# A change to a kernel

A Trainium2 kernel in Tile for eight cores. Each change is traced through the code before it is run; then its result is given, and at the end why.

## The inputs

From the reference program:

~~~python
kernel_name = 'mk_vit_tower_cls_d1_tok_img768_r4_ffe6b0'
~~~

The reference program's inputs, by name, type and shape, before any split over the cores:

~~~text
x: bfloat16 [8, 3, 128, 128]
cls_tok: bfloat16 [1, 1, 192]
L0_tok_W: bfloat16 [768, 192]
L0_tok_b: bfloat16 [192]
L0_tok_positions: bfloat16 [1, 192, 14, 14]
L0_tok_cls_embedding: bfloat16 [1, 1, 192]
L0_attn_Wqr: bfloat16 [192, 192]
L0_attn_Wqi: bfloat16 [192, 192]
L0_attn_Wkr: bfloat16 [192, 192]
L0_attn_Wki: bfloat16 [192, 192]
L0_attn_Wv: bfloat16 [192, 192]
L0_ffn_attn_q: bfloat16 [4, 192, 768]
L0_ffn_attn_k: bfloat16 [4, 192, 768]
L0_ffn_attn_v: bfloat16 [4, 192, 768]
L0_ffn_attn_o: bfloat16 [4, 768, 192]
L0_ffn_ffn_wi: bfloat16 [4, 192, 768]
L0_ffn_ffn_wo: bfloat16 [4, 768, 192]
L0_ffn_ln1: bfloat16 [4, 192]
L0_ffn_ln2: bfloat16 [4, 192]
L0_ffn_ln_f: bfloat16 [192]
L0_ffn_rel_emb: bfloat16 [32, 12]
L0_ffn_gate_w: bfloat16 [2, 192, 8]
L0_ffn_moe_w1: bfloat16 [2, 8, 192, 768]
L0_ffn_moe_w2: bfloat16 [2, 8, 768, 192]
~~~

## The kernel

This version passes the check below.

~~~python
import ml_dtypes
import numpy as np
import concourse.bass as bass
from concourse import mybir
BF = mybir.dt.bfloat16
F32 = mybir.dt.float32
AF = mybir.ActivationFunctionType
OP = mybir.AluOpType
AX = mybir.AxisListType
ET = mybir.EngineType
N = 66
D = 192
H = 12
L = 4
E = 8
FF = 768
NEG_BUCKETS = [0, 1, 2, 3, 4, 5, 6, 7, 8, 8, 8, 8, 9, 9, 9, 9, 10, 10, 10, 10, 10, 10, 10] + [11] * 9 + [12] * 14 + [13] * 18 + [14] * 2
POS_BUCKETS = [0] + [b + 16 for b in NEG_BUCKETS[1:]]
def input_shard_spec():
    return {"x": (("core_a", "core_b", "hbm"), None, None, None)}
def _consts():
    oh = np.zeros((32, 262), np.float32)
    for i in range(131):
        d = i - 65
        b = POS_BUCKETS[d] if d >= 0 else NEG_BUCKETS[-d]
        oh[b, i] = 1.0
        oh[b, 131 + 130 - i] = 1.0
    c = np.zeros((128, 268), np.float32)
    c[:, 0:128] = np.eye(128)
    for j in range(N):
        c[j, 128 + N - 1 - j] = 1.0
    c[0, 194] = 1.0
    c[1, 195] = 1.0
    c[2, 196 : 194 + N] = 1.0
    c[0:N, 260:268] = np.arange(8)
    return c.astype(ml_dtypes.bfloat16), oh.astype(ml_dtypes.bfloat16)
def kernel(tc, ins, outs):
    nc = tc.nc
    out = outs[0]
    cst_np, oh_np = _consts()
    cst_d = nc.inline_tensor(cst_np, name="cst")
    oh_d = nc.inline_tensor(oh_np, name="oh")
    idf_d = nc.inline_tensor(np.eye(96, 128, dtype=np.float32), name="idf")
    scr = nc.dram_tensor("bias_scr", [12, 262], BF)
    with (
        tc.tile_pool(name="w", bufs=1) as wp,
        tc.tile_pool(name="lw", bufs=3) as lwp,
        tc.tile_pool(name="mw", bufs=8) as mwp,
        tc.tile_pool(name="sb", bufs=2) as sp,
        tc.tile_pool(name="ph", bufs=1, space=bass.MemoryType.PSUM) as php,
        tc.tile_pool(name="pa", bufs=7, space=bass.MemoryType.PSUM) as pap,
    ):
        with tc.manual_schedule(engines={ET.PE, ET.Activation, ET.DVE, ET.Pool, ET.SP}):
            mine = _body(tc, nc, ins, scr, cst_d, oh_d, idf_d, wp, lwp, mwp, sp, php, pap)
        every = mwp.tile([33, 8, 2 * D], BF, name="every", tag="w1")
        with tc.collective(replica_groups=[list(range(8))], shared_outs=[every[:]], sems=1) as cc:
            (recv,) = cc.sems
            inc = cc.remote_dma_broadcast_einops(every[:], mine[:], remote_sem=recv, repeat="R p f -> S p R f")
            cc.wait_inc(recv, inc, acquire=[every[:]])
        nc.sync.dma_start(out=out[:, :, :].rearrange("r (p s) f -> p r (s f)", s=2), in_=every[:])
def _body(tc, nc, ins, scr, cst_d, oh_d, idf_d, wp, lwp, mwp, sp, php, pap):
    V, S, G, T = nc.vector, nc.scalar, nc.gpsimd, nc.tensor
    def ps(shape, dt=F32):
        return pap.tile(shape, dt, name="pa", tag="pa")
    def wt(shape, name, dt=BF):
        return wp.tile(shape, dt, name=name)
    def st(shape, name, dt=F32):
        return sp.tile(shape, dt, name=name, tag=name)
    def mm(o, lhsT, rhs, start=False, stop=True):
        T.matmul(o, lhsT, rhs, start=start, stop=stop, skip_group_check=True)
    x2 = lwp.tile([96, 2, FF], BF, name="x2", tag="wv")[:].rearrange("p a b -> p (a b)")
    xin = ins["x"]
    def load_x(r, c, eng):
        eng.dma_start(
            out=x2[r * 48 + c * 16 : r * 48 + (c + 1) * 16, 8 - 8 * r : 1032 - 8 * r].rearrange("p (a w) -> p a w", a=8),
            in_=xin[0, c, :, :].rearrange("(a i) w -> i a w", i=16),
        )
    wtok_t = wt([96, 8 * D + 32], "wtok")
    wtok = wtok_t[:, 0 : 8 * D].rearrange("p (j d) -> p j d", d=D)
    wtv = ins["L0_tok_W"][:, :].rearrange("(p r j) d -> r p j d", j=8, r=2)
    cst = wt([128, 268], "cst_sb")
    posf = wt([96, 2, 14, 14], "posf")
    rows = wt([3, D], "rows")
    relb = wt([32, H], "relb")
    oh = wt([32, 262], "oh_sb")
    lnr = wt([9, D], "lnr")
    idf = wt([96, 128], "idf_sb", F32)
    aw = {nm: wt([96, 2, D], "aw" + nm) for nm in ("Wqr", "Wqi", "Wkr", "Wki", "Wv")}
    def load_aw(nm, eng):
        eng.dma_start(out=aw[nm][:], in_=ins["L0_attn_" + nm][:, :].rearrange("(c p) d -> p c d", p=96))
    nc.sync.dma_start(out=wtok[0:48], in_=wtv[0])
    nc.scalar.dma_start(out=wtok[48:96], in_=wtv[1])
    for c, e0_, e1_ in ((2, G, G), (0, nc.sync, nc.scalar), (1, nc.sync, nc.scalar)):
        load_x(0, c, e0_)
        load_x(1, c, e1_)
    G.dma_start(out=posf[:], in_=ins["L0_tok_positions"][0].rearrange("(c p) a b -> p c a b", p=96))
    nc.sync.dma_start(out=cst[:], in_=cst_d[:])
    load_aw("Wkr", nc.scalar)
    load_aw("Wqr", nc.sync)
    load_aw("Wki", nc.sync)
    load_aw("Wqi", nc.sync)
    load_aw("Wv", nc.sync)
    S.preload_act_table_set("natural_log_exp_and_others")
    G.dma_start(out=rows[0:1, :], in_=ins["cls_tok"][0, :, :])
    G.dma_start(out=rows[1:2, :], in_=ins["L0_tok_cls_embedding"][0, :, :])
    G.dma_start(out=rows[2:3, :], in_=ins["L0_tok_b"][:].unsqueeze(0))
    G.dma_start(out=relb[:], in_=ins["L0_ffn_rel_emb"][:, :])
    G.dma_start(out=oh[:], in_=oh_d[:])
    G.dma_start(out=lnr[0:4, :], in_=ins["L0_ffn_ln1"][:, :])
    G.dma_start(out=lnr[4:8, :], in_=ins["L0_ffn_ln2"][:, :])
    G.dma_start(out=lnr[8:9, :], in_=ins["L0_ffn_ln_f"][:].unsqueeze(0))
    gw = {}
    def late_loads():
        G.dma_start(out=idf[:], in_=idf_d[:])
        for m in range(2):
            gw[2 * m + 1] = wt([96, 2, E], f"gw{m}")
            G.dma_start(out=gw[2 * m + 1][:], in_=ins["L0_ffn_gate_w"][m].rearrange("(c p) e -> p c e", p=96))
    wq, wk, wv, wo, wi, wf = [], [], [], [], [], []
    w1, w2 = {}, {}
    biasR = wt([N, H, N], "biasR")
    biasT = wt([N, H, N], "biasT")
    tb = wt([12, 262], "tb")
    def padded(pool, name, tag, n):
        t = pool.tile([128, n + 32], BF, name=name, tag=tag)
        G.memset(t[:, n : n + 32], 0.0)
        return t
    def load_layer(l):
        for lst, nm, key in ((wq, "wq", "attn_q"), (wk, "wk", "attn_k"), (wv, "wv", "attn_v")):
            t = lwp.tile([96, 2, FF], BF, name=f"{nm}{l}", tag=nm)
            nc.sync.dma_start(out=t[:], in_=ins["L0_ffn_" + key][l].rearrange("(c p) f -> p c f", p=96))
            lst.append(t)
        t = padded(lwp, f"wo{l}", "wo", 6 * D)
        nc.sync.dma_start(out=t[:, 0 : 6 * D].rearrange("p (t d) -> p t d", d=D), in_=ins["L0_ffn_attn_o"][l].rearrange("(t p) d -> p t d", p=128))
        wo.append(t)
        if l == 0:
            nc.sync.dma_start(out=scr[:, :], in_=tb[:])
        t = lwp.tile([96, 2, FF], BF, name=f"wi{l}", tag="wi")
        nc.sync.dma_start(out=t[:], in_=ins["L0_ffn_ffn_wi"][l].rearrange("(c p) f -> p c f", p=96))
        wi.append(t)
        t = padded(lwp, f"wf{l}", "wf", 6 * D)
        nc.sync.dma_start(out=t[:, 0 : 6 * D].rearrange("p (t x) -> p t x", t=3), in_=ins["L0_ffn_ffn_wo"][l].rearrange("(t p s) d -> p t (s d)", p=128, s=2))
        wf.append(t)
        if l == 0:
            scr_t = scr[:, :].tensor
            nc.sync.dma_start(out=biasR[:], in_=bass.AP(scr_t, 0, [[1, N], [262, H], [1, N]]))
            nc.sync.dma_start(out=biasT[:], in_=bass.AP(scr_t, 131, [[1, N], [262, H], [1, N]]))
    def load_moe(l):
        m = l // 2
        w1[l], w2[l] = [], []
        for e in range(0, E, 2):
            a = mwp.tile([96, 2, 2, FF], BF, name=f"w1_{m}_{e}", tag="w1")
            b = padded(mwp, f"w2_{m}_{e}", "w2", 12 * D)
            nc.sync.dma_start(out=a[:], in_=ins["L0_ffn_moe_w1"][m, e : e + 2].rearrange("e (c p) f -> p e c f", p=96))
            nc.sync.dma_start(out=b[:, 0 : 12 * D].rearrange("p (e t x) -> p e t x", e=2, t=3), in_=ins["L0_ffn_moe_w2"][m, e : e + 2].rearrange("e (t p s) d -> p e t (s d)", p=128, s=2))
            w1[l] += [a[:, 0], a[:, 1]]
            w2[l] += [b[:, 0 : 6 * D + 32], b[:, 6 * D : 12 * D + 32]]
    ident = cst[:, 0:128]
    i66 = cst[0:N, 0:N]
    i96 = cst[0:96, 0:96]
    anti = cst[0:N, 128 : 128 + N]
    sel = cst[0:3, 194 : 194 + N]
    ones_t = wt([128, 512], "ones")
    V.memset(ones_t[:], 1.0)
    ones = ones_t[0:96, 0:128]
    def bank():
        return ps([128, 512])
    def warm(n, t=None):
        t = t or bank()
        for _ in range(n):
            T.matmul(t[:], ones_t[:, 0:128], ones_t[:], start=True, stop=True)
    epst = {}
    for e_ in (1e-5, 1e-6, 1e-11):
        t = wt([128, 1], f"eps{len(epst)}", F32)
        V.memset(t[:], e_)
        epst[e_] = t
    kbd4 = wt([128, 3, 4, N], "kbd4")
    V.memset(kbd4[:], 0.0)
    vm = wt([N, 2, 672], "vm")
    V.memset(vm[:], 0.0)
    V.memset(wtok_t[:, 8 * D :], 0.0)
    ob = wt([N, 672], "ob")
    kbd = [wt([128, 6, 2, N], f"kbd{i}") for i in range(2)]
    vbd = [wt([N, 6, 2, 128], f"vbd{i}") for i in range(2)]
    e01 = wt([N, 2, 128], "e01")
    def late_consts():
        G.memset(ob[:], 0.0)
        G.memset(ob[:].rearrange("p (i w) -> p i w", w=112)[:, :, 0:16], 1.0)
        for i in range(2):
            G.memset(kbd[i][:], 0.0)
            G.memset(vbd[i][:], 0.0)
        G.memset(e01[:], 0.0)
        G.memset(e01[:, 0, 0:64], 1.0)
        G.memset(e01[:, 1, 64:128], 1.0)
    posc = wt([96, 2, 14, 8], "posc")
    pcv = posc[:].rearrange("p c a (b g) -> p (c a) b g", g=4)
    pfv = posf[:].rearrange("p c a (b g) -> p (c a) b g", g=7)
    V.tensor_copy(out=pcv[:, :, :, 0:1], in_=pfv[:, :, :, 0:1])
    V.tensor_copy(out=pcv[:, :, :, 1:4], in_=pfv[:, :, :, 1:6:2])
    wQ1 = wt([96, 2, H, 32], "wQ1")
    wQ2 = wt([96, 2, H, 32], "wQ2")
    wK1 = wt([96, 2, H, 32], "wK1")
    wVT = wt([96, 2, D], "wVT")
    def transp(nm):
        tp = ps([96, 2, D], BF)
        for c in range(2):
            for o in range(2):
                T.transpose(tp[:, c, o * 96 : (o + 1) * 96], aw[nm][:, o, c * 96 : (c + 1) * 96], i96)
        return tp, tp[:].rearrange("p c (h d) -> p c h d", d=16)
    hT0_t = php.tile([128, 2, N], F32, name="hT", tag="hT")
    hT0 = hT0_t[0:96]
    warm(8)
    for j in range(8):
        for c in range(2):
            mm(hT0_t[:, c, 2:N], wtok_t[:, j * D + c * 96 : j * D + c * 96 + 128], x2[:, 8 + j : 8 + j + 1009 : 16], start=(j == 0 and c == 0))
    for c in range(2):
        pc = posc[:, c].rearrange("p (b a) g -> p b a g", a=7)
        ho = hT0[:, c, 2:N].rearrange("p (b a g) -> p b a g", a=4, g=8)
        mm(ho[:, :, 0, :], i96, pc[:, :, 0, :])
        mm(ho[:, :, 1:4, :], i96, pc[:, :, 1:6:2, :])
    for c in range(2):
        mm(hT0[:, c, :], rows[:, c * 96 : (c + 1) * 96], sel)
    def chain(ssum, parts, eps, scale, nm, cols=N):
        lg = st([parts, cols], "lg" + nm)
        S.activation(lg[:], ssum, AF.Ln, bias=epst[eps][0:parts, :], scale=scale)
        rs = st([parts, cols], "rs" + nm)
        S.activation(rs[:], lg[:], AF.Exp, scale=-0.5)
        return rs
    def mean_sub(hb, raw, dt, nm):
        ms = ps([128, N])
        for c in range(2):
            mm(ms[:], ones, hb[:, c, :], start=(c == 0))
        hc = st([96, 2, N], "hc" + nm, dt)
        V.scalar_tensor_tensor(hc[:], ms[0:96, :].unsqueeze(1).to_broadcast([96, 2, N]), -1.0 / D, raw[:], op0=OP.mult, op1=OP.add)
        return hc
    def sumsq(sq):
        ss = ps([128, N])
        for c in range(2):
            mm(ss[:], ones, sq[:, c, :], start=(c == 0))
        return ss
    sqp = wt([96, 2, 128], "sqp")
    V.memset(sqp[:], 0.0)
    def sums(sq_, with_col):
        ss = ps([128, N + 1])
        for c in range(2):
            mm(ss[:, 0:N], ones, sq_[:, c, 0:N], start=(c == 0))
        if with_col:
            for c in range(2):
                mm(ss[:, N : N + 1], sq_[:, c, :], ones[:, 0:1])
        return ss
    raw0 = sp.tile([96, 2, N], F32, name="raw0", tag="raw0", bufs=1)
    hb = st([96, 2, N], "hb", BF)
    V.tensor_copy(out=hb[:], in_=hT0)
    S.copy(raw0[:], hT0)
    _, tkr = transp("Wkr")
    V.tensor_copy(out=wK1[:, :, :, 0:16], in_=tkr)
    _, tqr = transp("Wqr")
    hcb = mean_sub(hb, raw0, BF, "a")
    S.activation(sqp[:, :, 0:N], hcb[:], AF.Square)
    _, tki = transp("Wki")
    S.mul(wQ2[:, :, :, 16:32], tqr, -1.0)
    V.tensor_copy(out=wQ1[:, :, :, 0:16], in_=tqr)
    _, tqi = transp("Wqi")
    ss = sums(sqp, True)
    V.tensor_copy(out=wK1[:, :, :, 16:32], in_=tki)
    V.tensor_copy(out=wQ1[:, :, :, 16:32], in_=tqi)
    G.tensor_copy(out=wQ2[:, :, :, 0:16], in_=wQ1[:, :, :, 16:32])
    rs1 = chain(ss[:], 128, 1e-5, 1.0 / D, "m", N + 1)
    rs, rsc = rs1[:, 0:N], rs1[0:N, N : N + 1]
    tb_ps = ps([12, 262])
    T.matmul(tb_ps[:], relb[:], oh[:], start=True, stop=True)
    def proj(w, t, c):
        return w[:, c].rearrange("p h d -> p (h d)")[:, t * 128 : (t + 1) * 128]
    k1p = ps([128, 3, N])
    for t in range(3):
        for c in range(2):
            mm(k1p[:, t, :], proj(wK1, t, c), hcb[:, c, :], start=(t == 0 and c == 0))
    S.copy(tb[:], tb_ps[:])
    for i in range(4):
        sl = slice(i * 32, (i + 1) * 32)
        V.tensor_tensor(kbd4[sl, :, i, :], k1p[sl, :, :], rs[sl, :].unsqueeze(1).to_broadcast([32, 3, N]), op=OP.mult)
    q12 = wt([128, 6, N], "q12")
    for i, w in enumerate((wQ1, wQ2)):
        qp_ = ps([128, 3, N])
        for t in range(3):
            for c in range(2):
                mm(qp_[:, t, :], proj(w, t, c), hcb[:, c, :], start=(t == 0 and c == 0))
        S.copy(q12[:, 3 * i : 3 * i + 3, :], qp_[:])
    load_layer(0)
    load_layer(1)
    load_moe(1)
    load_layer(2)
    late_loads()
    late_consts()
    tp, _ = transp("Wv")
    V.tensor_copy(out=wVT[:], in_=tp[:])
    lnw_f = wt([96, 2, 9], "lnw_f", F32)
    srp, sip, zt, szt = [], [], [], []
    parts = (((0, 0, 4), (1, 0, 2)), ((1, 2, 4), (2, 0, 4)))
    for g in range(2):
        pr = []
        for o in (0, 3):
            p_ = ps([N, 6, N])
            col = 0
            for t, a, b in parts[g]:
                mm(p_[:, col : col + b - a, :], q12[:, o + t, :], kbd4[:, t, a:b, :], start=(col == 0))
                col += b - a
            pr.append(p_)
        s1 = st([N, 6, N], "s1")
        S.activation(s1[:], pr[0][:], AF.Square, scale=rsc)
        s2 = st([N, 6, N], "s2")
        S.activation(s2[:], pr[1][:], AF.Square, scale=rsc)
        z = s1
        V.scalar_tensor_tensor(z[:].rearrange("p a b -> p (a b)"), s1[:].rearrange("p a b -> p (a b)"), 1.6e-17, s2[:].rearrange("p a b -> p (a b)"), op0=OP.max, op1=OP.add)
        zt.append((s1, s2))
        if g == 0:
            v0p = ps([N, D])
            for c in range(2):
                mm(v0p[:], hcb[:, c, :], wVT[:, c, :], start=(c == 0))
            for c in range(2):
                V.tensor_scalar_mul(
                    vm[:, c, :].rearrange("p (i w) -> p i w", w=112)[:, :, 0:16],
                    v0p[:, c * 96 : (c + 1) * 96].rearrange("p (i d) -> p i d", d=16),
                    rsc,
                )
    sds = []
    for g in range(2):
        sc, lz = zt[g]
        S.activation(lz[:], sc[:], AF.Ln, scale=0.0625)
        S.activation(sc[:], lz[:], AF.Exp, scale=0.5)
        mx = st([N, 6], "mx")
        V.tensor_reduce(mx[:], sc[:], axis=AX.X, op=OP.max)
        sd = st([N, 6, N], "sd", BF)
        V.tensor_tensor(sd[:], sc[:], mx[:].unsqueeze(2).to_broadcast([N, 6, N]), op=OP.subtract)
        sds.append(sd)
    wb = bank()
    warm(6, wb)
    lnp = ps([96, 2, 10], BF)
    for c in range(2):
        T.transpose(lnp[:, c, 0:9], lnr[:, c * 96 : (c + 1) * 96], ident[0:9, 0:9])
    V.tensor_copy(out=lnw_f[:], in_=lnp[:, :, 0:9])
    iota8 = wt([N, 8], "iota8", F32)
    V.tensor_copy(out=iota8[:], in_=cst[0:N, 260:268])
    h1 = wt([96, 2, N], "h1", F32)
    hb = st([96, 2, N], "hb", BF)
    tqs = []
    for g in range(2):
        tq = ps([N, 6, N], BF)
        for j in range(6):
            T.transpose(tq[:, j, :], sds[g][:, j, :], i66)
        tqs.append(tq)
        warm(1, wb)
    pts = []
    for g in range(2):
        pt = st([N, 6, N], "pt", BF)
        S.activation(pt[:], tqs[g][:], AF.Exp)
        pts.append(pt)
    for g in range(2):
        pt = pts[g]
        sm = ps([128, N])
        for j in range(6):
            mm(sm[:], ob[:, j * 96 : j * 96 + 128], pt[:, j, :], start=(j == 0))
        cx = ps([128, N])
        for j in range(6):
            mm(cx[:], vm[:, g, j * 96 : j * 96 + 128], pt[:, j, :], start=(j == 0))
        lg = st([96, N], "lg0")
        S.activation(lg[:], sm[0:96, :], AF.Ln)
        rc = st([96, N], "rc0")
        S.activation(rc[:], lg[:], AF.Exp, scale=-1.0)
        cn = st([96, N], "cn0")
        V.tensor_tensor(cn[:], cx[0:96, :], rc[:], op=OP.mult)
        V.tensor_tensor(hb[:, g, :], cn[:], raw0[:, g, :], op=OP.add)
        V.tensor_tensor(h1[:, g, :], cn[:], raw0[:, g, :], op=OP.add)
    warm(1, wb)
    hc = mean_sub(hb, h1, F32, "b")
    hT_t = php.tile([128, 2, N], F32, name="hT", tag="hT")
    hT = hT_t[0:96]
    hres = wt([96, 2, N], "hres", F32)
    def lnb(col):
        return lnw_f[:, :, col : col + 1].to_broadcast([96, 2, N])
    def bc(rs, n, parts=128):
        return rs[0:parts, :].unsqueeze(1).to_broadcast([parts, n, N])
    def up(w, nx, t, pst, n_, start):
        for c in range(2):
            mm(pst[:, n_, :], w[:, c, t * 128 : (t + 1) * 128], nx[:, c, :], start=(start and c == 0))
    def upf(w, nx, t, pst, n_, start):
        o = (t // 2) * 256 + t % 2
        for c in range(2):
            mm(pst[:, n_, :], w[:, c, o : o + 255 : 2], nx[:, c, :], start=(start and c == 0))
    def down(w, act, t, n_):
        for c in range(2):
            mm(hT_t[:, c, :], w[:, t * D + c * 96 : t * D + c * 96 + 128], act[:, n_, :])
    def downf(w, act, t, n_):
        for c in range(2):
            o = t * D + c * 96
            mm(hT_t[:, c, :], w[:, o : o + 128], act[:, n_, :])
    for l in range(L):
        src = hc[:] if l == 0 else hT
        kb, vb = kbd[l % 2], vbd[l % 2]
        sq = st([96, 2, N], "sq", BF)
        S.activation(sq[:], src, AF.Square)
        hw = st([96, 2, N], "hw", BF)
        V.tensor_tensor(hw[:], src, lnb(l), op=OP.mult)
        ss = ps([128, N])
        sps = [ps([N, 6, N]) for _ in range(2)]
        stp = [ps([N, 6, N]) for _ in range(2)]
        qk = [ps([128, 2, 3, N]) for _ in range(2)]
        for g in range(2):
            mm(sps[g][:], anti, biasR[:, g * 6 : (g + 1) * 6, :], start=True)
        for c in range(2):
            mm(ss[:], ones, sq[:, c, :], start=(c == 0))
        for t in range(3):
            up(wq[l], hw, t, qk[0][:, 0], t, t == 0)
        for t in range(3):
            up(wk[l], hw, t, qk[0][:, 1], t, False)
        for t in range(3):
            up(wq[l], hw, 3 + t, qk[1][:, 0], t, t == 0)
        if l == 0:
            rs = chain(ss[:], 128, 1e-11, (1.0 + 1e-6) / D, "")
            rln = chain(ss[0:96, :], 96, 1e-5, 1.0 / D, "n")
        else:
            rs = chain(ss[:], 128, 1e-6, 1.0 / D, "")
        nx = st([96, 2, N], "nx", BF)
        G.tensor_tensor(nx[:], hw[:], bc(rs, 2, 96), op=OP.mult)
        if l == 0:
            G.tensor_tensor(hres[:], hc[:], bc(rln, 2, 96), op=OP.mult)
        q = st([128, 6, N], "q", BF)
        V.tensor_tensor(q[:, 0:3, :], qk[0][:, 0], bc(rs, 3), op=OP.mult)
        for hh in range(2):
            hs = slice(hh * 64, (hh + 1) * 64)
            V.tensor_tensor(kb[hs, 0:3, hh, :], qk[0][hs, 1], rs[hs, :].unsqueeze(1).to_broadcast([64, 3, N]), op=OP.mult)
        V.tensor_tensor(q[:, 3:6, :], qk[1][:, 0], bc(rs, 3), op=OP.mult)
        for g in range(2):
            mm(stp[g][:], anti, biasT[:, g * 6 : (g + 1) * 6, :], start=True)
        kp1 = ps([128, 3, N])
        for t in range(3):
            up(wk[l], nx, 3 + t, kp1, t, t == 0)
        for hh in range(2):
            hs = slice(hh * 64, (hh + 1) * 64)
            S.copy(kb[hs, 3:6, hh, :], kp1[hs])
        def scores(g):
            for j in range(3):
                t = 3 * g + j
                mm(sps[g][:, 2 * j : 2 * j + 2, :], q[:, t, :], kb[:, t])
            for j in range(6):
                h = g * 6 + j
                mm(stp[g][:, j, :], kb[:, h // 2, h % 2, :], q[:, h // 2, :])
            ng = st([N, 6], "ng", BF)
            V.tensor_reduce(ng[:], sps[g][:], axis=AX.X, op=OP.max, negate=True)
            return ng
        def vproj(f):
            vp = ps([N, 3, 2, 64])
            for c in range(2):
                mm(vp[:], nx[:, c, :], wv[l][:, c, f * 384 : (f + 1) * 384], start=(c == 0))
            return vp
        def vevac(f, vp, a, eng):
            o_, i_ = vb[:, f * 3 : (f + 1) * 3, a, a * 64 : (a + 1) * 64], vp[:, :, a, :]
            if eng is S:
                S.copy(o_, i_)
            else:
                V.tensor_copy(out=o_, in_=i_)
        ngs = [scores(0), scores(1)]
        vp = vproj(0)
        vevac(0, vp, 0, V)
        vevac(0, vp, 1, V)
        pts = []
        for g in range(2):
            for j in range(6):
                mm(stp[g][:, j, :], ngs[g][:, j : j + 1].to_broadcast([N, N]), i66)
            pt = st([N, 6, N], "pt", BF)
            S.activation(pt[:], stp[g][:], AF.Exp)
            pts.append(pt)
        vp = vproj(1)
        vevac(1, vp, 0, V)
        vevac(1, vp, 1, V)
        if l == 0:
            T.matmul(hT_t[:], idf[:], hres[:], start=True, stop=True, skip_group_check=True)
        sms, cxs = [None, None], [None, None]
        for g in (1, 0):
            sms[g] = ps([128, 3, N])
            cxs[g] = ps([128, 3, N])
        css, lgs = [], []
        for g in range(2):
            pt, sm, cx = pts[g], sms[g], cxs[g]
            ptv = pt[:].rearrange("p (t a) q -> p t a q", a=2)
            for a in range(2):
                mm(sm[:], e01[:, a, :], ptv[:, :, a, :], start=(a == 0))
            for j in range(6):
                h = g * 6 + j
                mm(cx[:, j // 2, :], vb[:, h // 2, h % 2, :], pt[:, j, :], start=(j == 0))
            lg = st([128, 3, N], "lg2")
            S.activation(lg[:], sm[:], AF.Ln)
            lgs.append(lg)
        for g in range(2):
            rc = st([128, 3, N], "rc2")
            S.activation(rc[:], lgs[g][:], AF.Exp, scale=-1.0)
            cs = st([128, 3, N], "cs", BF)
            V.tensor_tensor(cs[:], cxs[g][:], rc[:], op=OP.mult)
            css.append(cs)
        wb = bank()
        for g in range(2):
            warm(2 - g, wb)
            for j in range(3):
                down(wo[l], css[g], g * 3 + j, j)
        moe = l in (1, 3)
        sq = sqp if moe else st([96, 2, N], "sq", BF)
        S.activation(sq[:, :, 0:N], hT, AF.Square)
        ha = st([128, 6, N], "ha", BF)
        hw = st([96, 2, N], "hw", BF)
        V.tensor_tensor(hw[:], hT, lnb(4 + l), op=OP.mult)
        if not moe:
            ss = ps([128, N])
            hps = [ps([128, 3, N]) for _ in range(2)]
            warm(1, wb)
            for c in range(2):
                mm(ss[:], ones, sq[:, c, :], start=(c == 0))
            for t in range(3):
                upf(wi[l], hw, t, hps[0], t, t == 0)
            rs = chain(ss[:], 128, 1e-6, 1.0 / D, "")
            for t in range(3):
                upf(wi[l], hw, 3 + t, hps[1], t, t == 0)
            for g in range(2):
                V.scalar_tensor_tensor(ha[:, 3 * g : 3 * g + 3, :], hps[g][:, 0:3, :], 0.0, bc(rs, 3), op0=OP.max, op1=OP.mult)
            warm(2, wb)
            for t in range(6):
                downf(wf[l], ha, t, t)
            if l == 0:
                load_layer(3)
                load_moe(3)
            continue
        warm(1, wb)
        ss = sums(sqp, True)
        gp = ps([N, E])
        for c in range(2):
            mm(gp[:], hw[:, c, :], gw[l][:, c, :], start=(c == 0))
        rs1 = chain(ss[:], 128, 1e-6, 1.0 / D, "m", N + 1)
        rs, rsc = rs1[:, 0:N], rs1[0:N, N : N + 1]
        nx = st([96, 2, N], "nx", BF)
        G.tensor_tensor(nx[:], hw[:], bc(rs, 2, 96), op=OP.mult)
        t8 = st([N, 8], "t8")
        V.max(t8[:], gp[:])
        ix = st([N, 8], "ix", mybir.dt.uint32)
        V.max_index(ix[:], t8[:], gp[:])
        dl = st([N, 1], "dl")
        V.tensor_tensor(dl[:], t8[:, 1:2], t8[:, 0:1], op=OP.subtract)
        ixf = st([N, 2], "ixf")
        V.tensor_copy(out=ixf[:], in_=ix[:, 0:2])
        ex = st([N, 1], "ex")
        S.activation(ex[:], dl[:], AF.Exp, scale=rsc)
        S.preload_act_table_set("gelu_and_others")
        m0 = st([N, E], "m0")
        V.tensor_scalar(m0[:], iota8[:], ixf[:, 0:1], None, op0=OP.is_equal)
        m1 = st([N, E], "m1")
        V.tensor_scalar(m1[:], iota8[:], ixf[:, 1:2], None, op0=OP.is_equal)
        hps = [ps([128, 3, N]) for _ in range(2)]
        for g in range(2):
            for t in range(3):
                upf(wi[l], hw, 3 * g + t, hps[g], t, t == 0)
        cwb = sp.tile([128, E, N], BF, name="cwb", tag="cwb", bufs=1)
        cw = st([N, E], "cw", BF)
        ges, zss = {}, {}
        def w1mm(e, src):
            hp = ps([128, 6, N])
            for t in range(6):
                upf(w1[l][e], src, t, hp, t, t == 0)
            return hp
        def gelu(e, src):
            ge = sp.tile([128, 6, N], BF, name="ge", tag="ge", bufs=4)
            S.activation(ge[:], src, AF.Gelu)
            ges[e] = ge
        def scaled(e, hp):
            zs = st([128, 6, N], "s1")
            V.tensor_tensor(zs[:], hp[:], bc(rs, 6), op=OP.mult)
            gelu(e, zs[:])
        def w2e(e):
            gg = sp.tile([128, 6, N], BF, name="gg", tag="gg", bufs=3)
            V.tensor_tensor(gg[:], ges[e][:], cwb[:, e, :].unsqueeze(1).to_broadcast([128, 6, N]), op=OP.mult)
            for t in range(6):
                downf(w2[l][e], gg, t, t)
        def relu_scaled(g):
            V.scalar_tensor_tensor(ha[:, 3 * g : 3 * g + 3, :], hps[g][:], 0.0, bc(rs, 3), op0=OP.max, op1=OP.mult)
        def cwbc(f):
            cp = ps([128, 4, N])
            for e in range(4):
                mm(cp[:, e, :], cw[:, f * 4 + e : f * 4 + e + 1].to_broadcast([N, 128]), i66, start=(e == 0))
            V.tensor_copy(out=cwb[:, f * 4 : f * 4 + 4, :], in_=cp[:])
        hp0 = w1mm(0, hw)
        hp1 = w1mm(1, hw)
        relu_scaled(0)
        scaled(0, hp0)
        den = st([N, 1], "den")
        V.tensor_scalar_add(den[:], ex[:], 1.0)
        rcp = st([N, 1], "rcp")
        V.reciprocal(rcp[:], den[:])
        cwu = st([N, E], "cwu")
        V.scalar_tensor_tensor(cwu[:], m1[:], ex[:], m0[:], op0=OP.mult, op1=OP.add)
        V.tensor_scalar_mul(cw[:], cwu[:], rcp[:])
        relu_scaled(1)
        scaled(1, hp1)
        hp2 = w1mm(2, nx)
        gelu(2, hp2[:])
        for t in range(6):
            downf(wf[l], ha, t, t)
        hp3 = w1mm(3, nx)
        gelu(3, hp3[:])
        cwbc(0)
        for e in range(E):
            w2e(e)
            if e == 1:
                cwbc(1)
            if e + 4 < E:
                hp = w1mm(e + 4, nx)
                gelu(e + 4, hp[:])
            if e + 4 == E - 1:
                S.preload_act_table_set("natural_log_exp_and_others")
    sq = st([96, 2, N], "sq", BF)
    S.activation(sq[:], hT, AF.Square)
    ss = sumsq(sq)
    fo = sp.tile([96, 2, N], F32, name="fo", tag="raw0", bufs=1)
    V.tensor_tensor(fo[:], hT, lnb(8), op=OP.mult)
    rs = chain(ss[:], 128, 1e-6, 1.0 / D, "")
    f2 = sp.tile([96, 2, N], F32, name="f2", tag="f2", bufs=1)
    V.tensor_tensor(f2[:], fo[:], bc(rs, 2, 96), op=OP.mult)
    fb = st([96, 2, N], "fb", BF)
    V.tensor_tensor(fb[:], f2[:], h1[:], op=OP.add)
    ot = ps([33, 2, D], BF)
    for s_ in range(2):
        for c in range(2):
            T.transpose(ot[:, s_, c * 96 : (c + 1) * 96], fb[:, c, s_ : N : 2], i96)
    mine = wt([33, 2 * D], "mine")
    V.tensor_copy(out=mine[:], in_=ot[:].rearrange("p a d -> p (a d)"))
    return mine
~~~

## The check

Each version is built for the chip and then run in the instruction-level simulator with its race detector on. The run must end, and the outputs must be finite and agree with the reference within bounds. A version can fail by a data race, a semaphore race, a deadlock, NaN or inf, wrong values, a read of memory that it has not written, or a refusal by the build. The simulator fills memory that was never written with NaN and refuses most reads of bytes that still belong to an earlier tile. Tile gives a tile its slot at its first write; tiles of one tag take their slots in the order in which the code first writes them, while other ready work may be reordered; a deadlock over slots is found when the kernel is built. The race detector takes semaphore waits and drains, with what follows from them, as order. Queue order serves between TensorE's matmuls and transposes, except in the row-tile case below; on another engine it does not order a compute instruction's write after an earlier compute instruction's read, whatever the distance. It also counts as data races, when nothing orders them, two engines on one PSUM bank and 32-partition quadrant, reads included; two matmuls from different row tiles of one tiling mode into one bank and quadrant; and two Pool instructions in which different Q7 cores both read or both write the same 16 partitions, the cores being counted from each operand's start partition. A wait on an engine's compute instruction covers its earlier compute instructions. Most reads of SBUF or PSUM bytes last written under another tensor's name are refused, padding included.

## Change 1, to the kernel above

~~~diff
--- before.py
+++ after.py
@@ -179,15 +179,13 @@
     V.memset(vm[:], 0.0)
     V.memset(wtok_t[:, 8 * D :], 0.0)
     ob = wt([N, 672], "ob")
-    kbd = [wt([128, 6, 2, N], f"kbd{i}") for i in range(2)]
-    vbd = [wt([N, 6, 2, 128], f"vbd{i}") for i in range(2)]
+    vbd = [wt([N, 6, 4, 64], f"vbd{i}") for i in range(2)]
     e01 = wt([N, 2, 128], "e01")
     def late_consts():
         G.memset(ob[:], 0.0)
         G.memset(ob[:].rearrange("p (i w) -> p i w", w=112)[:, :, 0:16], 1.0)
         for i in range(2):
-            G.memset(kbd[i][:], 0.0)
-            G.memset(vbd[i][:], 0.0)
+            G.memset(vbd[i][:, :, 1:3, :], 0.0)
         G.memset(e01[:], 0.0)
         G.memset(e01[:, 0, 0:64], 1.0)
         G.memset(e01[:, 1, 64:128], 1.0)
@@ -395,7 +393,7 @@
             mm(hT_t[:, c, :], w[:, o : o + 128], act[:, n_, :])
     for l in range(L):
         src = hc[:] if l == 0 else hT
-        kb, vb = kbd[l % 2], vbd[l % 2]
+        vb = vbd[l % 2]
         sq = st([96, 2, N], "sq", BF)
         S.activation(sq[:], src, AF.Square)
         hw = st([96, 2, N], "hw", BF)
@@ -424,61 +422,53 @@
         if l == 0:
             G.tensor_tensor(hres[:], hc[:], bc(rln, 2, 96), op=OP.mult)
         q = st([128, 6, N], "q", BF)
+        k = st([128, 6, N], "k", BF)
         V.tensor_tensor(q[:, 0:3, :], qk[0][:, 0], bc(rs, 3), op=OP.mult)
-        for hh in range(2):
-            hs = slice(hh * 64, (hh + 1) * 64)
-            V.tensor_tensor(kb[hs, 0:3, hh, :], qk[0][hs, 1], rs[hs, :].unsqueeze(1).to_broadcast([64, 3, N]), op=OP.mult)
+        V.tensor_tensor(k[:, 0:3, :], qk[0][:, 1], bc(rs, 3), op=OP.mult)
         V.tensor_tensor(q[:, 3:6, :], qk[1][:, 0], bc(rs, 3), op=OP.mult)
         for g in range(2):
             mm(stp[g][:], anti, biasT[:, g * 6 : (g + 1) * 6, :], start=True)
         kp1 = ps([128, 3, N])
         for t in range(3):
             up(wk[l], nx, 3 + t, kp1, t, t == 0)
-        for hh in range(2):
-            hs = slice(hh * 64, (hh + 1) * 64)
-            S.copy(kb[hs, 3:6, hh, :], kp1[hs])
+        S.copy(k[:, 3:6, :], kp1[:])
         def scores(g):
-            for j in range(3):
-                t = 3 * g + j
-                mm(sps[g][:, 2 * j : 2 * j + 2, :], q[:, t, :], kb[:, t])
-            for j in range(6):
-                h = g * 6 + j
-                mm(stp[g][:, j, :], kb[:, h // 2, h % 2, :], q[:, h // 2, :])
+            for a_, b_, o_ in ((q, k, sps[g]), (k, q, stp[g])):
+                for j in range(6):
+                    h = g * 6 + j
+                    hs = slice((h % 2) * 64, (h % 2) * 64 + 64)
+                    mm(o_[:, j, :], a_[hs, h // 2, :], b_[hs, h // 2, :])
             ng = st([N, 6], "ng", BF)
             V.tensor_reduce(ng[:], sps[g][:], axis=AX.X, op=OP.max, negate=True)
             return ng
-        def vproj(f):
-            vp = ps([N, 3, 2, 64])
-            for c in range(2):
-                mm(vp[:], nx[:, c, :], wv[l][:, c, f * 384 : (f + 1) * 384], start=(c == 0))
-            return vp
-        def vevac(f, vp, a, eng):
-            o_, i_ = vb[:, f * 3 : (f + 1) * 3, a, a * 64 : (a + 1) * 64], vp[:, :, a, :]
-            if eng is S:
-                S.copy(o_, i_)
-            else:
-                V.tensor_copy(out=o_, in_=i_)
-        ngs = [scores(0), scores(1)]
-        vp = vproj(0)
-        vevac(0, vp, 0, V)
-        vevac(0, vp, 1, V)
-        pts = []
-        for g in range(2):
+        def vproj(f, vp, c):
+            mm(vp[:], nx[:, c, :], wv[l][:, c, f * 384 : (f + 1) * 384], start=(c == 0))
+        def vevac(f, vp, cp):
+            cp(vb[:, f * 3 : (f + 1) * 3, 0:4:3, :], vp[:])
+        def probs(g, ng):
             for j in range(6):
-                mm(stp[g][:, j, :], ngs[g][:, j : j + 1].to_broadcast([N, N]), i66)
+                mm(stp[g][:, j, :], ng[:, j : j + 1].to_broadcast([N, N]), i66)
             pt = st([N, 6, N], "pt", BF)
             S.activation(pt[:], stp[g][:], AF.Exp)
-            pts.append(pt)
-        vp = vproj(1)
-        vevac(1, vp, 0, V)
-        vevac(1, vp, 1, V)
+            return pt
+        ngs = [scores(0), scores(1)]
+        vp0 = ps([N, 3, 2, 64])
+        vproj(0, vp0, 0)
+        pts = [probs(0, ngs[0])]
+        vproj(0, vp0, 1)
+        pts.append(probs(1, ngs[1]))
+        vevac(0, vp0, V.tensor_copy)
+        vp1 = ps([N, 3, 2, 64])
+        vproj(1, vp1, 0)
+        vproj(1, vp1, 1)
+        vevac(1, vp1, S.copy)
         if l == 0:
             T.matmul(hT_t[:], idf[:], hres[:], start=True, stop=True, skip_group_check=True)
         sms, cxs = [None, None], [None, None]
         for g in (1, 0):
             sms[g] = ps([128, 3, N])
             cxs[g] = ps([128, 3, N])
-        css, lgs = [], []
+        css = []
         for g in range(2):
             pt, sm, cx = pts[g], sms[g], cxs[g]
             ptv = pt[:].rearrange("p (t a) q -> p t a q", a=2)
@@ -486,19 +476,17 @@
                 mm(sm[:], e01[:, a, :], ptv[:, :, a, :], start=(a == 0))
             for j in range(6):
                 h = g * 6 + j
-                mm(cx[:, j // 2, :], vb[:, h // 2, h % 2, :], pt[:, j, :], start=(j == 0))
-            lg = st([128, 3, N], "lg2")
-            S.activation(lg[:], sm[:], AF.Ln)
-            lgs.append(lg)
-        for g in range(2):
+                a = h % 2
+                mm(cx[:, j // 2, :], vb[:, h // 2, 2 * a : 2 * a + 2, :].rearrange("p a d -> p (a d)"), pt[:, j, :], start=(j == 0))
             rc = st([128, 3, N], "rc2")
-            S.activation(rc[:], lgs[g][:], AF.Exp, scale=-1.0)
+            V.reciprocal(rc[:], sm[:])
             cs = st([128, 3, N], "cs", BF)
-            V.tensor_tensor(cs[:], cxs[g][:], rc[:], op=OP.mult)
+            V.tensor_tensor(cs[:], cx[:], rc[:], op=OP.mult)
             css.append(cs)
         wb = bank()
         for g in range(2):
-            warm(2 - g, wb)
+            if g == 0:
+                warm(1, wb)
             for j in range(3):
                 down(wo[l], css[g], g * 3 + j, j)
         moe = l in (1, 3)
@@ -527,50 +515,43 @@
                 load_layer(3)
                 load_moe(3)
             continue
-        warm(1, wb)
         ss = sums(sqp, True)
+        hps = [ps([128, 3, N]) for _ in range(2)]
         gp = ps([N, E])
         for c in range(2):
             mm(gp[:], hw[:, c, :], gw[l][:, c, :], start=(c == 0))
+        for g in range(2):
+            for t in range(3):
+                upf(wi[l], hw, 3 * g + t, hps[g], t, t == 0)
         rs1 = chain(ss[:], 128, 1e-6, 1.0 / D, "m", N + 1)
         rs, rsc = rs1[:, 0:N], rs1[0:N, N : N + 1]
         nx = st([96, 2, N], "nx", BF)
-        G.tensor_tensor(nx[:], hw[:], bc(rs, 2, 96), op=OP.mult)
         t8 = st([N, 8], "t8")
         V.max(t8[:], gp[:])
+        dl = st([N, 1], "dl")
+        V.tensor_tensor(dl[:], t8[:, 1:2], t8[:, 0:1], op=OP.subtract)
         ix = st([N, 8], "ix", mybir.dt.uint32)
         V.max_index(ix[:], t8[:], gp[:])
-        dl = st([N, 1], "dl")
-        V.tensor_tensor(dl[:], t8[:, 1:2], t8[:, 0:1], op=OP.subtract)
-        ixf = st([N, 2], "ixf")
-        V.tensor_copy(out=ixf[:], in_=ix[:, 0:2])
+        V.tensor_tensor(nx[:], hw[:], bc(rs, 2, 96), op=OP.mult)
         ex = st([N, 1], "ex")
         S.activation(ex[:], dl[:], AF.Exp, scale=rsc)
         S.preload_act_table_set("gelu_and_others")
+        ixf = st([N, 2], "ixf")
+        G.tensor_copy(out=ixf[:], in_=ix[:, 0:2])
         m0 = st([N, E], "m0")
-        V.tensor_scalar(m0[:], iota8[:], ixf[:, 0:1], None, op0=OP.is_equal)
+        G.tensor_scalar(m0[:], iota8[:], ixf[:, 0:1], None, op0=OP.is_equal)
         m1 = st([N, E], "m1")
-        V.tensor_scalar(m1[:], iota8[:], ixf[:, 1:2], None, op0=OP.is_equal)
-        hps = [ps([128, 3, N]) for _ in range(2)]
-        for g in range(2):
-            for t in range(3):
-                upf(wi[l], hw, 3 * g + t, hps[g], t, t == 0)
+        G.tensor_scalar(m1[:], iota8[:], ixf[:, 1:2], None, op0=OP.is_equal)
         cwb = sp.tile([128, E, N], BF, name="cwb", tag="cwb", bufs=1)
         cw = st([N, E], "cw", BF)
-        ges, zss = {}, {}
-        def w1mm(e, src):
+        ges = {}
+        def w1mm(e):
             hp = ps([128, 6, N])
             for t in range(6):
-                upf(w1[l][e], src, t, hp, t, t == 0)
-            return hp
-        def gelu(e, src):
-            ge = sp.tile([128, 6, N], BF, name="ge", tag="ge", bufs=4)
-            S.activation(ge[:], src, AF.Gelu)
+                upf(w1[l][e], nx, t, hp, t, t == 0)
+            ge = sp.tile([128, 6, N], BF, name="ge", tag="ge", bufs=5)
+            S.activation(ge[:], hp[:], AF.Gelu)
             ges[e] = ge
-        def scaled(e, hp):
-            zs = st([128, 6, N], "s1")
-            V.tensor_tensor(zs[:], hp[:], bc(rs, 6), op=OP.mult)
-            gelu(e, zs[:])
         def w2e(e):
             gg = sp.tile([128, 6, N], BF, name="gg", tag="gg", bufs=3)
             V.tensor_tensor(gg[:], ges[e][:], cwb[:, e, :].unsqueeze(1).to_broadcast([128, 6, N]), op=OP.mult)
@@ -583,35 +564,30 @@
             for e in range(4):
                 mm(cp[:, e, :], cw[:, f * 4 + e : f * 4 + e + 1].to_broadcast([N, 128]), i66, start=(e == 0))
             V.tensor_copy(out=cwb[:, f * 4 : f * 4 + 4, :], in_=cp[:])
-        hp0 = w1mm(0, hw)
-        hp1 = w1mm(1, hw)
+        w1mm(0)
+        w1mm(1)
         relu_scaled(0)
-        scaled(0, hp0)
         den = st([N, 1], "den")
         V.tensor_scalar_add(den[:], ex[:], 1.0)
+        relu_scaled(1)
         rcp = st([N, 1], "rcp")
         V.reciprocal(rcp[:], den[:])
         cwu = st([N, E], "cwu")
         V.scalar_tensor_tensor(cwu[:], m1[:], ex[:], m0[:], op0=OP.mult, op1=OP.add)
         V.tensor_scalar_mul(cw[:], cwu[:], rcp[:])
-        relu_scaled(1)
-        scaled(1, hp1)
-        hp2 = w1mm(2, nx)
-        gelu(2, hp2[:])
+        w1mm(2)
+        cwbc(0)
         for t in range(6):
             downf(wf[l], ha, t, t)
-        hp3 = w1mm(3, nx)
-        gelu(3, hp3[:])
-        cwbc(0)
+        w1mm(3)
+        cwbc(1)
+        w1mm(4)
         for e in range(E):
             w2e(e)
-            if e == 1:
-                cwbc(1)
-            if e + 4 < E:
-                hp = w1mm(e + 4, nx)
-                gelu(e + 4, hp[:])
-            if e + 4 == E - 1:
-                S.preload_act_table_set("natural_log_exp_and_others")
+            if e + 5 < E:
+                w1mm(e + 5)
+                if e + 5 == E - 1:
+                    S.preload_act_table_set("natural_log_exp_and_others")
     sq = st([96, 2, N], "sq", BF)
     S.activation(sq[:], hT, AF.Square)
     ss = sumsq(sq)
~~~

### Trace

1. Hunks in diff order.
- Constants: `kbd` is dropped. `vbd` becomes [66, 6, 4, 64], and Pool zeroes only planes 1:3.
- Layer head: `kb` is dropped.
- q/k: there is a new tag "k", [128, 6, 66] BF. One VectorE write covers tiles 0:3 and one ScalarE copy covers 3:6.
- `scores`: 64-partition slices of q and k feed `sps[g]` and `stp[g]`.
- V path: `vproj` is split per c, `vevac` becomes a single strided copy, and `probs` is interleaved.
- Softmax tail: `V.reciprocal` from PSUM replaces the Ln/Exp pair, and there are fewer warm matmuls.
- MoE: `hps` moves earlier, `nx` moves to VectorE, and the masks move to Pool. All experts use `nx`, "ge" has 5 buffers, and both `cwbc` calls come before the expert loop.

2. `vbd`: do the old zero blocks still hold? For head parity a the stationary operand is `vb[:, h // 2, 2 * a : 2 * a + 2, :]`. With a=0 it is planes 0,1, which are V then zero. With a=1 it is planes 2,3, which are zero then V. `0:4:3` writes planes 0 and 3, and the memset covers 1 and 2. The view "p a d -> p (a d)" is contiguous at 128 elements. Both sides of the copy are [66, 3, 2, 64]. Every plane is written for f=0 and f=1 before cx reads it, so the layout closes.

3. `k`: are all bytes written before use? The VectorE op fills 0:3 from `qk[0][:, 1]` times rs over 128 partitions. The `S.copy` fills 3:6 from kp1, whose moving operand nx is already normalised. q is filled by two VectorE ops. Heads 0 to 5 read tiles 0..2, and heads 6 to 11 read tiles 3..5. Nothing is unwritten.

4. `scores`, run by hand for g=0, first operand triple (q, k, sps[0]):
- j=0: h=0, hs=0:64, `mm(sps[0][:, 0, :], q[0:64, 0, :], k[0:64, 0, :])`.
- j=1: h=1, hs=64:128, `mm(sps[0][:, 1, :], q[64:128, 0, :], k[64:128, 0, :])`.
- j=5: h=5, hs=64:128, tile 2, column block 5.

For g=1, j=0, h is 6, so the rows are 0:64 again and the tile is 3. The values are right: each head's 64 channels occupy one half of a tile, and the product contracts exactly those. The block-diagonal zeros are no longer needed for correct arithmetic.

5. Is accumulation right? `mm(sps[g][:], anti, biasR..., start=True)` sets the bits over 396 columns in quadrants 0..2. The score matmuls have start=False and add. `stp[g]` is likewise opened with biasT. 396 fp32 is 1584 bytes, so all six j share one 2 KiB bank. The numbers close.

6. Which array tiles do these matmuls use? Before, the contraction was over all 128 partitions (`q[:, t, :]`, `kb[:, t]`), so there was one row tile. Now K=64 starts at partition 0 for even j and at 64 for odd j. The tensor-engine page of the Trainium skill takes the row position from the operand's start partition. So j=0 sits in the upper 64 rows and j=1 in the lower 64. The mode is the same, since both have K=64 and M=66. Output partitions 0..65 are the same, hence quadrants 0, 1 and 2 of the same bank.

7. Does anything order j=0 against j=1? Both are TensorE instructions, with no semaphore wait or other engine's instruction between them. Their operands q and k were ready before j=0. Their column ranges (0:66 and 66:132) are disjoint, so no data dependence separates them. Even a dependence inside PE would give queue order alone. The PSUM page of the Trainium skill says two TensorE writes from different row tiles of one tiling mode into one bank and quadrant collide. The check says queue order does not serve across row tiles. So (0,1), (1,2) up to (4,5) each form such a pair, for `sps` and for `stp`, in both g and all four layers. The first pair is in layer 0, g=0. This is a PSUM race.

8. Could the passing code show the pattern is harmless? Its contractions are over 128, 96 or 66 partitions, or short ones starting at partition 0 (`sel` with 3, `relb` with 32, `lnr` with 9). None starts at 64, so it offers no counterexample.

9. PSUM slots, which a build-time deadlock would hit earlier. First writes in a layer are sps0, sps1, ss, qk0, qk1, stp0, stp1, which makes seven. kp1 needs ss or a qk, and those are released by `chain`, q and k work that depends on nothing later. vp0 and vp1 reuse further freed banks. sm0, cx0, sm1 and cx1 come after sps and stp have readers already issued. In MoE, ss, hps0, hps1, gp and two expert banks make six. The removed `warm(1, wb)` only shortens wb's life. No cycle appears.

10. SBUF rings. "ge" with 5 buffers holds experts 0..4. Expert 5 is written after `w2e(0)` has read slot 0, and expert 7 after `w2e(2)`. The loop trips e=0,1,2 call `w1mm(5)`, `w1mm(6)` and `w1mm(7)`, so all eight entries of `ges` exist before `w2e` asks for them. cwb planes 0:4 and 4:8 are both filled before the first `w2e`. cw is ready before `cwbc(0)`, because the VectorE chain to it waits only on ex, m0 and m1.

11. Space: dropping two kbd tiles frees 2 × 1584 bytes. Two k buffers of 792 bytes and one more ge of 792 cost less than that.

12. Operands: the Pool ops read ix, ixf and iota8, all in SBUF, all starting at partition 0, so each core stays on its own partitions. `V.reciprocal` has one PSUM input and writes fp32 to SBUF. sm is a sum of exponentials and positive. `tensor_tensor` on cx and rc has one PSUM input. hps and `gp` are read only by VectorE. These are legal, and Tile orders them.

13. Weighing: slots, shapes, zero planes and values hold. The row-tile pairs of step 7 occur on every schedule, beginning in layer 0 with `scores(0)`. The forecast is a data race reported on the PSUM bank of `sps[0]`, between the j=0 and j=1 matmuls.

Verdict before the run: it fails with a data race (chance of passing: 5 in 100).

### Result

The version failed with a data race.

~~~text
concourse.bass_interp.WorkerRaceCondition: Worker process crashed during simulation: 1 (exit code 1), 2 (exit code 1), 3 (exit code 1), 4 (exit code 1), 5 (exit code 1), 6 (exit code 1), 7 (exit code 1), 8 (exit code 1)
Worker 1 raised bass_rust.PsumBankConflict: PSUM bank conflict (core 0): PE WRITE(pa_504) and the earlier PE WRITE(pa_504) both use PSUM bank 5, partitions 0-31, and nothing orders them: the earlier instruction is PE instruction #330 and engine PE is only synchronized with PE instructions through #300. PSUM collision: two Tensor Engine matmuls from different row tiles (stationary operands at SBUF partitions 0 and 64, tiling mode 64x128) write the same PSUM bank quadrant (partitions 0-65 and 0-65) without ordering. The PE array runs different row tiles of one tiling mode concurrently; on trn2 t [cut]
Prior Instruction I-558 :  PE Matmult wait:S[DVE_88]>=41 out=[dt.float32@pa_504_set:[[396, 66], [1, 66]]] in=[dt.bfloat16@k_544_set:[[396, 64], [1, 66]], dt.bfloat16@q_543_set:[[396, 64], [1, 66]]] start_tensor_calc=False stop_tensor_calc=True tile_size=(64, 128) tile_position=(0, 0) ldweights=False  layer=timed_kernel
Current Instruction I-559 :  PE Matmult out=[dt.float32@pa_504_set+66:[[396, 66], [1, 66]]] in=[dt.bfloat16@k_544_set+25344:[[396, 64], [1, 66]], dt.bfloat16@q_543_set+25344:[[396, 64], [1, 66]]] start_tensor_calc=False stop_tensor_calc=True tile_size=(64, 128) tile_position=(64, 0) ldweights=False  layer=timed_kernel
Prior Instruction Traceback:
File "kernel.py", line 54, in kernel
mine = _body(tc, nc, ins, scr, cst_d, oh_d, idf_d, wp, lwp, mwp, sp, php, pap)
File "kernel.py", line 454, in _body
ngs = [scores(0), scores(1)]
File "kernel.py", line 440, in scores
mm(o_[:, j, :], a_[hs, h // 2, :], b_[hs, h // 2, :])
~~~

## Trying a fix

Step 7 of the trace found it: I-558 and I-559 are j=0 and j=1 of `scores(0)`, from row tiles (0, 0) and (64, 0), both writing pa_504, bank 5. Each bank must take one row tile, so `sps` and `stp` are regrouped by head parity; their readers follow.

~~~diff
--- before.py
+++ after.py
@@ -404,5 +404,5 @@
         qk = [ps([128, 2, 3, N]) for _ in range(2)]
         for g in range(2):
-            mm(sps[g][:], anti, biasR[:, g * 6 : (g + 1) * 6, :], start=True)
+            mm(sps[g][:], anti, biasR[:, g : H : 2, :], start=True)
         for c in range(2):
             mm(ss[:], ones, sq[:, c, :], start=(c == 0))
@@ -428,5 +428,5 @@
         V.tensor_tensor(q[:, 3:6, :], qk[1][:, 0], bc(rs, 3), op=OP.mult)
         for g in range(2):
-            mm(stp[g][:], anti, biasT[:, g * 6 : (g + 1) * 6, :], start=True)
+            mm(stp[g][:], anti, biasT[:, g : H : 2, :], start=True)
         kp1 = ps([128, 3, N])
         for t in range(3):
@@ -436,7 +436,6 @@
             for a_, b_, o_ in ((q, k, sps[g]), (k, q, stp[g])):
                 for j in range(6):
-                    h = g * 6 + j
-                    hs = slice((h % 2) * 64, (h % 2) * 64 + 64)
-                    mm(o_[:, j, :], a_[hs, h // 2, :], b_[hs, h // 2, :])
+                    hs = slice(g * 64, g * 64 + 64)
+                    mm(o_[:, j, :], a_[hs, j, :], b_[hs, j, :])
             ng = st([N, 6], "ng", BF)
             V.tensor_reduce(ng[:], sps[g][:], axis=AX.X, op=OP.max, negate=True)
@@ -471,12 +470,11 @@
         css = []
         for g in range(2):
-            pt, sm, cx = pts[g], sms[g], cxs[g]
-            ptv = pt[:].rearrange("p (t a) q -> p t a q", a=2)
+            sm, cx = sms[g], cxs[g]
             for a in range(2):
-                mm(sm[:], e01[:, a, :], ptv[:, :, a, :], start=(a == 0))
+                mm(sm[:], e01[:, a, :], pts[a][:, 3 * g : 3 * g + 3, :], start=(a == 0))
             for j in range(6):
                 h = g * 6 + j
                 a = h % 2
-                mm(cx[:, j // 2, :], vb[:, h // 2, 2 * a : 2 * a + 2, :].rearrange("p a d -> p (a d)"), pt[:, j, :], start=(j == 0))
+                mm(cx[:, j // 2, :], vb[:, h // 2, 2 * a : 2 * a + 2, :].rearrange("p a d -> p (a d)"), pts[a][:, h // 2, :], start=(j == 0))
             rc = st([128, 3, N], "rc2")
             V.reciprocal(rc[:], sm[:])
~~~

Group 0 now holds the even heads at partition 0 and group 1 the odd heads at 64, so no bank takes both row tiles. Slot j holds head 2j+g in bias, maximum, `pt`, sum and context alike. Bank and buffer counts stay the same. The remaining risks are the full-height bias and maximum matmuls sharing a bank with row tile 64, though in another tiling mode, and a fault later in the change that the stop in layer 0 hid. Chance of passing: 83 in 100.

The patched version passed the check.

The run confirms that sorting the score banks by head parity clears the race and keeps the values within bounds; the patched version was not run on a chip. The patch cures the fault. It adds dependences: `scores(0)` now also needs `q[:, 3:6, :]` and `k[:, 3:6, :]`, and the first `sm` and `cx` need both `pts`. "Slot j holds head 2j+g" is true of the bias, the scores, the maximum and `pt`, not of the sum and context: `sm` and `cx` of group g still hold heads 6g to 6g+5, and only their reads of `pts` follow the parity order. "Each bank must take one row tile" is too strong: ordered writes would also do. No other printed contraction starts at partition 64.

## Why change 1 failed

The deciding rule stands in the message and on the PSUM page of the Trainium skill: matmuls from different row tiles of one tiling mode may not write one bank and quadrant unordered. Before the change, the zeros in `kb` removed the other head, so the score matmuls contracted over all 128 partitions and used one row tile.

The hazard is real on the chip too. The PSUM page records error 1004 for such pairs at 4 or more fp32 columns, and these write 66. This kernel on a chip: not run.

The trace in hindsight. Step 7 decided it, on the row positions of step 6 and the shared bank of step 5.

Recounted: 6 × 66 × 4 = 1584 bytes per score bank; 6 × 2 × 66 × 2 = 1584 per `kbd` tile; 6 × 66 × 2 = 792 for `k` and `ge`; `w1mm(e + 5)` runs for e = 0, 1, 2. Step 8's list holds: no contraction in the passing kernel starts at 64.

The patched version keeps the `vbd` planes, the PSUM reciprocal, the Pool masks and the five `ge` buffers, and still has no `kbd`. Its pass bears out steps 2, 3, 10 and 12 for the check. Step 9's slot order stays as it was, since the regrouping adds no bank and moves no first write.

To carry over. When a change replaces zero-padded full-height matmuls by slices of the contraction rows, list each matmul's row tile, tiling mode and output bank: two from different row tiles of one mode, such as those at partitions 0 and 64 here, may not write one bank and quadrant unless something beyond queue order orders them, even in disjoint columns.
